# A change to a kernel

A Trainium2 kernel in raw Bass. Each change is traced through the code before it is run; then its result is given, and at the end why.

## The inputs

From the reference program:

~~~python
kernel_name = 'mk_gnn_resnorm_d1_gnn_r8_304728'
_drawn_inputs = setup_inputs
def setup_inputs(seed: int=0):
    np.random.seed(seed)
    _w = jnp.asarray
    def _rec_inputs():
        import jax
        import jax.numpy as jnp
        _gk = jax.random.key(seed)
        x = -0.000202 + 1 * jax.random.normal(jax.random.fold_in(_gk, 1), (12500, 64), jnp.float32)
        src = jax.random.randint(jax.random.fold_in(_gk, 2), (400000,), 0, 12500, jnp.int32)
        dst = jax.random.randint(jax.random.fold_in(_gk, 3), (400000,), 0, 12500, jnp.int32)
        _o = jnp.argsort(dst, stable=True)
        src = src[_o]
        dst = dst[_o]
        edge_attr_16 = 0.000196303 + 1.00016 * jax.random.normal(jax.random.fold_in(_gk, 11), (400000, 16), jnp.float32)
        return (x, src, dst, edge_attr_16)
    x, src, dst, edge_attr_16 = _rec_inputs()
    def _L0_gnn_setup():
        import jax, jax.numpy as jnp
        import numpy as np
        N_NODES = 12500
        N_EDGES = 200000
        HIDDEN = 64
        EDGE_DIM = 16
        key = jax.random.key(seed)
        ks = jax.random.split(key, 9)
        x = jax.random.normal(ks[0], (N_NODES, HIDDEN), dtype=jnp.float32)
        edge_index = jax.random.randint(ks[1], (2, N_EDGES), 0, N_NODES, dtype=jnp.int32)
        edge_attr = jax.random.normal(ks[2], (N_EDGES, EDGE_DIM), dtype=jnp.float32)
        s1 = 1.0 / np.sqrt(HIDDEN * 2 + EDGE_DIM)
        s2 = 1.0 / np.sqrt(HIDDEN)
        s3 = 1.0 / np.sqrt(HIDDEN * 2)
        W1 = jax.random.uniform(ks[3], (HIDDEN * 2 + EDGE_DIM, HIDDEN), jnp.float32, -s1, s1)
        b1 = jax.random.uniform(ks[4], (HIDDEN,), jnp.float32, -s1, s1)
        W2 = jax.random.uniform(ks[5], (HIDDEN, HIDDEN), jnp.float32, -s2, s2)
        b2 = jax.random.uniform(ks[6], (HIDDEN,), jnp.float32, -s2, s2)
        W3 = jax.random.uniform(ks[7], (HIDDEN * 2, HIDDEN), jnp.float32, -s3, s3)
        b3 = jax.random.uniform(ks[8], (HIDDEN,), jnp.float32, -s3, s3)
        return {'x': x, 'edge_index': edge_index, 'edge_attr': edge_attr, 'W1': W1, 'b1': b1, 'W2': W2, 'b2': b2, 'W3': W3, 'b3': b3}
    _L0_gnn_all = _L0_gnn_setup()
    _L0_gnn_in = {k: v for k, v in _L0_gnn_all.items() if k in ('W1', 'b1', 'W2', 'b2', 'W3', 'b3')}
    del _L0_gnn_all
    return {'x': x, 'src': src, 'dst': dst, 'edge_attr_16': edge_attr_16, 'L0_gnn_W1': _L0_gnn_in['W1'], 'L0_gnn_b1': _L0_gnn_in['b1'], 'L0_gnn_W2': _L0_gnn_in['W2'], 'L0_gnn_b2': _L0_gnn_in['b2'], 'L0_gnn_W3': _L0_gnn_in['W3'], 'L0_gnn_b3': _L0_gnn_in['b3']}
def setup_inputs(seed=0):
    import zlib
    import numpy as np
    out = dict(_drawn_inputs(seed))
    spreads = {}
    factors = {}
    for name, (base, spread) in spreads.items():
        noise = np.random.default_rng([zlib.crc32(name.encode()), seed]).standard_normal(out[name].shape)
        drawn = base * np.exp(spread * noise) if base else spread * noise
        out[name] = jnp.asarray(drawn.astype(out[name].dtype))
    for name, factor in factors.items():
        out[name] = (out[name] * factor).astype(out[name].dtype)
    return out
~~~

## The kernel

This version passes the check below. Parts that the changes do not touch are left out, as marked.

~~~python
import concourse.bass as bass
import concourse.mybir as mybir
from contextlib import ExitStack
def gnn_layer(nc, x, src, dst, edge_attr, W1, b1, W2, b2, W3, b3, out):
    F32, I32, F32R = mybir.dt.float32, mybir.dt.int32, mybir.dt.float32r
    ALU, ACT, AX = mybir.AluOpType, mybir.ActivationFunctionType, mybir.AxisListType
    P = 128
    N, H = x.shape
    E, D = edge_attr.shape
    T = 8
    HT = T // 2
    G = P * T
    FULL = E // G
    TT = (E - FULL * G) // P
    assert 0 < TT < T and E == FULL * G + TT * P and 2 * H == P and T * D == P
    NG = FULL + 1
    WIN = P - H - D
    LASTW = N - WIN
    IOTA = slice(WIN, 2 * WIN)
    OH, XS, EA = slice(0, WIN), slice(WIN, WIN + H), slice(WIN + H, P)
    NT = -(-N // P)
    NPAD = NT * P
    N0 = (NT - 1) * P
    NREM = N - N0
    EPS = 1e-5
    C = HT * P
    B = 24
    BODIES = FULL // B
    S = 12
    CH = 8
    RING = 3
    NW = 6
    LEAD = 3
    CHUNKS = FULL // CH
    assert B % S == 0 and B == CH * RING and B % NW == 0 and FULL - CHUNKS * CH < CH - 1 and FULL > BODIES * B
    LT = B * G * N // (E * P)
    LN = LT * P
    PER_GROUP = LN // B
    LOTS = BODIES - 1
    LAST_T = NT - LOTS * LT
    SETTLED = 4
    LOT_READ, LOT_SUM, LOT_ZC, LOT_SILU, LOT_MEAN, LOT_SQ, LOT_STD, LOT_NORM, LOT_STORE = 8, 9, 10, 11, 12, 13, 14, 15, 17
    assert LN % B == 0 and LAST_T == T and LT < T and SETTLED <= LOT_READ
    QF = FULL // P
    QR = FULL - QF * P
    Q = QF + 1
    PER_BODY = 12
    PICKED = T - 1
    PARTS = 2
    HB = C // H
    ROUNDS = 2
    PLACES = ROUNDS * HB
    SETS = -(-NT // PLACES)
    PLACE_MASK = P * (PLACES - 1)
    PIECES = [(r, c) for r in range(ROUNDS) for c in range(SETS) if c * PLACES + r * HB < NT]
    NP = len(PIECES)
    assert P * PLACES * (1 << (SETS - 1).bit_length()) > NPAD and PER_BODY % 2 == 0
    AFTER_SUMS, AFTER_SECOND, AFTER_FIRST = range(3)
    SPOTS = 3 * B
    def spot(piece):
        return piece * SPOTS // (PER_BODY * NP)
    KEY_MASK = sum(P * PLACES << i for i in range((SETS - 1).bit_length())) + P - 1
    BEGUN = [spot(i * NP) for i in range(PER_BODY)]
    HALF = [spot(i * NP + sum(r == 0 for r, _ in PIECES) - 1) for i in range(PER_BODY)]
    ENDED = [spot(i * NP + NP - 1) for i in range(PER_BODY)]
    KEYED = [min(h + 1, e) for h, e in zip(HALF, ENDED)]
    TARGET = [e // 3 + 3 for e in ENDED]
    assert len(set(t % B for t in TARGET)) == PER_BODY and max(TARGET) < B + S
    FIRST_PICK, BODY_OF = min(TARGET), {t % B: i for i, t in enumerate(TARGET)}
    def picked(g):
        i = BODY_OF.get(g % B)
        return i is not None and 0 <= (g - TARGET[i]) // B < BODIES
    def tiles_of(g):
        return TT if g == FULL else T - picked(g)
    def rows_landed(k, v):
        def upto(g):
            return sum(tiles_of(h) for h in range(g % S, g + 1, S))
        if isinstance(k, int):
            return 16 * upto(k * B + v)
        each = upto(2 * B + v) - upto(B + v)
        assert all(upto(q * B + v) == upto(B + v) + (q - 1) * each for q in range(1, BODIES) if q * B + v < FULL)
        return k * (16 * each) + 16 * (upto(B + v) - each)
    ctx = ExitStack()
    with ctx:
        def sb(name, shape, dt=F32):
            return ctx.enter_context(nc.sbuf_tensor(name, shape, dt))
        def pb(name, banks=()):
            return ctx.enter_context(nc.psum_tensor(name, [P, *banks, C], F32))
        def sem(name):
            return ctx.enter_context(nc.semaphore(name))
        node_d = nc.dram_tensor("node_terms", [NPAD, 2 * H], F32, kind="Internal").ap()
        sums = sb("sums", [P, NPAD])
        parts = sb("parts", [P, PARTS, NT, H], F32R)
        edge_in = sb("edge_in", [P, S, T, P])
        src_i = sb("src_i", [P, RING, CH, T], I32)
        dst_i = sb("dst_i", [P, RING, CH, T], I32)
        ea = sb("ea", [P, RING, CH, T * D])
        dst_g = sums[:, 0:Q * G].bitcast(I32).rearrange("p (q e) -> p q e", e=G)
        xs = sums[:, Q * G:Q * G + NT * H].rearrange("p (k f) -> p k f", f=H)
        at_first, at_last = (sums[:, Q * G + NT * H + i * G:Q * G + NT * H + (i + 1) * G] for i in range(2))
        assert (Q + 2) * G + NT * H <= NPAD
        ident = sb("ident", [P, P])
        iota = sb("iota", [P, P])
        ones = sb("ones", [P, P])
        zero_col = sb("zero_col", [P, 1])
        w_in = sb("w_in", [P, NW, H])
        w_dst = sb("w_dst", [P, H])
        w_node = sb("w_node", [P, 2, 2, H])
        b_node = sb("b_node", [P, 2, H])
        w2_bd = sb("w2_bd", [P, P])
        w3a = sb("w3a", [P, H])
        b1_col = sb("b1_col", [P, 1])
        b2_rep = sb("b2_rep", [P, H])
        base_bc = sb("base_bc", [P, Q * P])
        base_i = sb("base_i", [1, Q * P], I32)
        no_node = sb("no_node", [P, T], I32)
        hi = sb("hi", [P, Q])
        lo = sb("lo", [P, Q])
        base_g = sb("base_g", [P, Q])
        base_diag = sb("base_diag", [P, Q, P])
        early = sb("early", [P, Q])
        outside = sb("outside", [P, 2])
        outside_all = sb("outside_all", [2, 1])
        flags_i = sb("flags_i", [2, 1], I32)
        tail_dst = sb("tail_dst", [P, TT], I32)
        tail_ends = sb("tail_ends", [P, 2, TT])
        ends = sb("ends", [P, Q + 1])
        ends_all = sb("ends_all", [P, 1])
        key_of = sb("key_of", [P, SETS])
        place_of = sb("place_of", [P, PLACES])
        find_i = sb("find_i", [P, 2], I32)
        find = sb("find", [P, 2])
        key_diag = sb("key_diag", [P, P])
        hot_place = [sb("hot_place0", [P, 2, HB]), sb("hot_place1", [P, 2, HB], I32)]
        kept = sb("kept", [P, HB, H])
        rows_T = sb("rows_T", [P, 2, SETS, P], F32R)
        dst_rel = sb("dst_rel", [P, 2, T])
        in_T = sb("in_T", [P, 2, C])
        h_T = sb("h_T", [P, C])
        msg = sb("msg", [P, HT, 2, H])
        beyond = sb("beyond", [P, 4, T])
        masked = sb("masked", [P, C])
        every = sb("every", [P, H])
        pair = sb("pair", [P, 2, 2, H])
        lot_T = sb("lot_T", [P, LN])
        y = sb("y", [P, T, H])
        term = sb("term", [P, T, H])
        total = sb("total", [P, T])
        var = sb("var", [P, T])
        rstd = sb("rstd", [P, T])
        tables = sb("tables", [P, 1])
        done_mark = sb("done_mark", [1, 1])
        in_ps = pb("in_ps", (2,))
        z1_ps = pb("z1_ps")
        z2_ps = pb("z2_ps")
        agg_ps = pb("agg_ps")
        pick_ps = [pb("pick_ps0"), pb("pick_ps1")]
        upd_ps = pb("upd_ps")
        s_zeroed = sem("zeroed")
        s_ident = sem("ident_made")
        s_const = sem("iotas_made")
        s_dst_g = sem("dst_g_loaded")
        s_x = sem("x_loaded")
        s_w = sem("weights_loaded")
        s_chk = sem("check_step")
        s_base = sem("base_spread")
        s_out_T = sem("outside_transposed")
        s_flag = sem("general_known")
        s_split = sem("split_step")
        s_xT = sem("x_transposed")
        s_xTc = sem("x_T_copied")
        s_node = sem("node_terms_done")
        s_nodec = sem("node_terms_copied")
        s_noded = [sem("node_terms_stored0"), sem("node_terms_stored1")]
        s_clear = sem("sums_cleared")
        s_src = [sem(f"src_loaded{q}") for q in range(RING)]
        s_dst = [sem(f"dst_loaded{q}") for q in range(RING)]
        s_ea = [sem(f"ea_loaded{q}") for q in range(RING)]
        s_tail = sem("tail_src_loaded")
        s_tail_dst = sem("tail_dst_loaded")
        s_tail_ea = sem("tail_ea_loaded")
        s_win = [sem(f"window_loaded{w}") for w in range(NW)]
        s_xg = [sem(f"x_gathered{s}") for s in range(S)]
        s_eac = sem("ea_placed")
        s_rel = sem("dst_rel_made")
        s_oh = sem("onehot_made")
        s_in_T = sem("edge_in_transposed")
        s_in_c = sem("edge_in_copied")
        s_z1 = sem("z1_done")
        s_h = sem("h_done")
        s_z2 = sem("z2_done")
        s_biased = sem("z2_biased")
        s_msg = sem("messages_done")
        s_cut = sem("tail_cut")
        s_every = sem("tiles_summed")
        s_masked = sem("messages_masked")
        s_other = sem("second_node_summed")
        s_pair = sem("pair_made")
        s_agg = sem("window_summed")
        s_added = sem("window_added")
        s_find = sem("find_step")
        s_diag = sem("key_diag_made")
        s_keys = sem("keys_spread")
        s_rowsT = sem("rows_T_made")
        s_round = sem("round_done")
        s_picked = sem("rows_picked")
        s_row = sem("picked_tile_made")
        a_clear = sem("any_cleared")
        a_load = sem("any_loaded")
        a_gath = [sem("any_x_src_gathered"), sem("any_x_dst_gathered")]
        a_eac = sem("any_ea_placed")
        a_rel = sem("any_dst_rel_made")
        a_T = sem("any_edge_in_transposed")
        a_Tc = sem("any_edge_in_copied")
        a_z1 = sem("any_z1_done")
# ... lines 216 to 223 left out
            def __init__(self, of):
                self.term, self.x = sem(f"{of}_term_loaded"), sem(f"{of}_x_loaded")
                self.read, self.summed, self.z3 = sem(f"{of}_read"), sem(f"{of}_summed"), sem(f"{of}_z3_done")
                self.upd, self.res, self.tot = sem(f"{of}_update_done"), sem(f"{of}_residual_added"), sem(f"{of}_features_summed")
                self.cen, self.sq, self.sqr = sem(f"{of}_centred"), sem(f"{of}_squared"), sem(f"{of}_squares_summed")
                self.var, self.std, self.rstd = sem(f"{of}_variance_done"), sem(f"{of}_std_done"), sem(f"{of}_rstd_done")
                self.norm, self.out = sem(f"{of}_normalised"), sem(f"{of}_stored")
# ... lines 231 to 233 left out
        ANY = 2
        SRC, DST = 0, 1
        REST = CHUNKS * CH
# ... lines 237 to 249 left out
        BANKS = [(k, min(k + HT, NT)) for k in range(0, NT, HT)]
# ... lines 251 to 253 left out
        def row(w):
            return w.rearrange("(a n) -> a n", a=1)
        def column(w):
            return w.rearrange("(n a) -> n a", a=1)
        msg_all = msg[:, :, :, :].rearrange("p c a f -> p (c a f)")
        def done(k, v):
            return k * B + (v + 1)
        def ring(v):
            return v // CH % RING, v % CH
        def loaded(k, v):
            return k * 16 + 16 * (v // B + 1)
        @block.sync
        def _(sp):
            def load_chunk(c, q):
                sp.dma_start(src_i[:, q, :, :], src_c[c]).then_inc(s_src[q], 16)
                sp.dma_start(dst_i[:, q, :, :], dst_c[c]).then_inc(s_dst[q], 16)
                sp.dma_start(ea[:, q, :, :], ea_c[c]).then_inc(s_ea[q], 16)
            def load_rest(q):
                many = FULL - REST
                sp.dma_start(src_i[:, q, 0:many, :], src_r).then_inc(s_src[q], 16)
                sp.dma_start(dst_i[:, q, 0:many, :], dst_r).then_inc(s_dst[q], 16)
                sp.dma_start(ea[:, q, 0:many, :], ea_r).then_inc(s_ea[q], 16)
                sp.dma_start(src_i[:, q, many, 0:TT], src_t).then_inc(s_tail, 16)
                sp.dma_start(dst_i[:, q, many, 0:TT], dst_t).then_inc(s_tail_dst, 16)
                sp.dma_start(dst_i[:, q, many, TT:T], no_node[:, TT:T]).then_inc(s_tail_dst, 16)
                sp.dma_start(ea[:, q, many, 0:TT * D], ea_t).then_inc(s_tail_ea, 16)
# ... lines 280 to 305 left out
            def load_window(g, w):
                at = sp.value_load(base_i[0:1, bass.ds(g, 1)], min_val=0, max_val=LASTW)
                sp.dma_start(w_in[OH, w, :], node_d[bass.ds(at, WIN), 0:H]).then_inc(s_win[w], 16)
            def load_lot(n, b):
                sp.wait_ge(lots.out, n * 16 + 16)
                sp.dma_start(y[:, 0:LT, :], x[bass.ds(b * LN, LN), :].rearrange("(k p) f -> p k f", p=P)).then_inc(lots.x, 16)
                sp.dma_start(term[:, 0:LT, :],
                             node_d[bass.ds(b * LN, LN), H:2 * H].rearrange("(k p) f -> p k f", p=P)).then_inc(lots.term, 16)
            def store_lot(n, b):
                sp.wait_ge(lots.norm, n + 1)
                sp.dma_start(out[bass.ds(b * LN, LN), :].rearrange("(k p) f -> p k f", p=P), y[:, 0:LT, :]).then_inc(lots.out, 16)
            def body(k, with_lot=True, last=False):
                for u in range(B):
                    if with_lot and u == 0:
                        load_lot(k - 1, k - 1)
                    sp.wait_ge(s_z1, done(k, u))
                    load_window(k * B + (u + NW), u % NW)
                    if u % CH == CH - 1:
                        if not last:
                            load_chunk(k * RING + (RING + u // CH), u // CH)
                        elif u < CH:
                            load_rest(u // CH)
                    if with_lot and u == LOT_STORE:
                        store_lot(k - 1, k - 1)
            def redo(first):
                with sp.Fori(0, LOTS) as b:
                    load_lot(b + first, b)
                    store_lot(b + first, b)
                sp.wait_ge(lots.out, 16 * (first + LOTS + 1))
# ... lines 335 to 356 left out
                def load_any(g):
                    sp.dma_start(src_i[:, 0, 0, :], src_v[g]).then_inc(a_load, 16)
                    sp.dma_start(dst_i[:, 0, 0, :], dst_v[g]).then_inc(a_load, 16)
                    sp.dma_start(ea[:, 0, 0, :], ea_v[g]).then_inc(a_load, 16)
# ... lines 361 to 380 left out
        def _(pool):
# ... lines 382 to 393 left out
            def gather(indices, to_slot, tiles, arrived):
                for t in range(tiles):
                    pool.indirect_dma_start(
                        out=edge_in[:, to_slot, t, XS], out_offset=None, in_=x[:, :],
                        in_offset=bass.IndirectOffsetOnAxis(ap=indices[:, t:t + 1], axis=0),
                    ).then_inc(arrived, 16)
            def fill(k, v, tiles):
                q, column_of = ring(v)
                if column_of == 0:
                    pool.wait_ge(s_src[q], loaded(k, v))
                    pool.nop(nofuse=True)
                gather(src_i[:, q, column_of, :], v % S, tiles, s_xg[v % S])
# ... lines 406 to 410 left out
                def refill(k, v, tiles):
                    pool.wait_ge(s_in_T, done(k, v - S))
                    pool.nop(nofuse=True)
                    fill(k, v, tiles)
# ... lines 415 to 424 left out
                def gather_both(tiles):
                    gather(src_i[:, 0, 0, :], SRC, tiles, a_gath[SRC])
                    gather(dst_i[:, 0, 0, :], DST, tiles, a_gath[DST])
# ... lines 428 to 434 left out
        def _(act):
            act.wait_ge(s_zeroed, 2)
            loads = [(w_in[XS, w, :], W1[0:H, :]) for w in range(NW)]
            loads += [(w_in[EA, w, :], W1[2 * H:2 * H + D, :]) for w in range(NW)]
            loads += [(w_dst[XS, :], W1[H:2 * H, :])]
            for a in range(2):
                half = slice(a * H, a * H + H)
# ... lines 442 to 455 left out
            def place_ea(k, v, tail=False):
                q, column_of = ring(v)
                act.wait_ge(s_ea[q], loaded(k, v))
                if tail:
                    act.wait_ge(s_tail_ea, 16)
                nc.scalar.copy(edge_in[:, v % S, :, EA],
                               ea[:, q, column_of, :].rearrange("p (t d) -> p t d", d=D)).then_inc(s_eac, 1)
            def copy_inputs(k, v):
                act.wait_ge(s_in_T, done(k, v))
                nc.scalar.copy(in_T[:, :, :], in_ps[:, :, :]).then_inc(s_in_c, 1)
            def first_silu(k, v):
                act.wait_ge(s_z1, done(k, v))
                nc.scalar.activation(h_T[:, :], z1_ps[:, :], ACT.Silu, bias=b1_col[:, :]).then_inc(s_h, 1)
            def second_silu(k, v):
                act.wait_ge(s_biased, done(k, v))
                nc.scalar.activation(z2_ps[:, :], z2_ps[:, :], ACT.Silu, bias=zero_col[:, :]).then_inc(s_msg, 1)
# ... lines 472 to 474 left out
            def read_lot(n, b):
                nc.scalar.copy(lot_T[:, :], sums[:, bass.ds(b * LN, LN)]).then_inc(lots.read, 1)
            def update(of, n, m):
                act.wait_ge(of.summed, n + 1)
                nc.scalar.activation(term[:, 0:m, :], term[:, 0:m, :], ACT.Silu, bias=zero_col[:, :]).then_inc(of.upd, 1)
            def deviation(of, n, m):
                act.wait_ge(of.var, n + 1)
                nc.scalar.activation(rstd[:, 0:m], var[:, 0:m], ACT.Sqrt).then_inc(of.std, 1)
                nc.scalar.activation(tables[:, :], zero_col[:, :], ACT.Silu, bias=zero_col[:, :])
            def step(k, u, with_lot=False):
                copy_inputs(k, u + 1)
                if not (isinstance(k, int) and k * B + u + LEAD > FULL):
                    place_ea(k, u + LEAD, tail=isinstance(k, int) and k * B + u + LEAD == FULL)
                second_silu(k, u)
                if with_lot and u == LOT_READ:
                    act.wait_ge(s_added, k * B + SETTLED)
                    read_lot(k - 1, k - 1)
                if with_lot and u == LOT_SILU:
                    update(lots, k - 1, LT)
                if with_lot and u == LOT_STD:
                    deviation(lots, k - 1, LT)
                first_silu(k, u + 1)
            def redo(first):
                with act.Fori(0, LOTS) as b:
                    act.wait_ge(s_sums, 1)
                    read_lot(b + first, b)
                    update(lots, b + first, LT)
                    deviation(lots, b + first, LT)
# ... lines 503 to 517 left out
            with act.Else():
                def any_group(g, loaded_to, tiles):
                    act.wait_ge(a_load, loaded_to)
                    nc.scalar.copy(edge_in[:, SRC, 0:tiles, EA],
                                   ea[:, 0, 0, 0:tiles * D].rearrange("p (t d) -> p t d", d=D)).then_inc(a_eac, 1)
                    act.wait_ge(a_z1, g + 1)
                    nc.scalar.activation(h_T[:, :], z1_ps[:, :], ACT.Silu, bias=b1_col[:, :]).then_inc(a_h, 1)
                    act.wait_ge(a_biased, g + 1)
                    nc.scalar.activation(msg_all, msg_all, ACT.Silu, bias=zero_col[:, :]).then_inc(a_msg, 1)
# ... lines 527 to 534 left out
        def _(dve):
            steps = [0]
            def step_of(ins):
                ins.then_inc(s_chk, 1)
                steps[0] += 1
                dve.wait_ge(s_chk, steps[0])
# ... lines 541 to 564 left out
            nc.vector.tensor_sub(early[:, :], early[:, :], base_g[:, :])
            step_of(nc.vector.scalar_tensor_tensor(out=hi[:, :], in0=hi[:, :], scalar=float(1 - WIN), in1=lo[:, :],
                                                   op0=ALU.add, op1=ALU.max))
            nc.vector.tensor_reduce(outside[:, 0:1], hi[:, :], AX.X, ALU.max)
            step_of(nc.vector.tensor_tensor(early[:, :], early[:, :], hi[:, :], ALU.max))
            def at_ends(dst_of, first, last, n, out_of):
                for to, of in ((first, 0), (last, n - 1)):
                    ins = nc.vector.tensor_tensor(to, dst_of, dst_of[:, :, of:of + 1].to_broadcast(dst_of.shape), ALU.is_equal)
                step_of(ins)
                step_of(nc.vector.tensor_tensor(first, first, last, ALU.max))
                return nc.vector.tensor_reduce(out_of, first, AX.XY, ALU.min)
            for q in range(Q):
                step_of(at_ends(dst_g[:, q, :].rearrange("p (r t) -> p r t", t=T), at_first.rearrange("p (r t) -> p r t", t=T),
                                at_last.rearrange("p (r t) -> p r t", t=T), T, ends[:, q:q + 1]))
            step_of(at_ends(tail_dst[:, :].unsqueeze(1), tail_ends[:, 0:1, :], tail_ends[:, 1:2, :], TT, ends[:, Q:Q + 1]))
            step_of(nc.vector.tensor_reduce(ends_all[:, :], ends[:, :], AX.X, ALU.min))
            step_of(nc.vector.tensor_scalar(ends_all[:, :], ends_all[:, :], -1.0, 1.0, ALU.mult, ALU.add))
            step_of(nc.vector.tensor_tensor(outside[:, 0:1], outside[:, 0:1], ends_all[:, :], ALU.max))
            step_of(nc.vector.tensor_reduce(outside[:, 1:2], early[:, :], AX.X, ALU.max))
            dve.wait_ge(s_out_T, 1)
            step_of(nc.vector.tensor_reduce(outside_all[:, :], z2_ps[0:2, 0:P], AX.X, ALU.max))
            dve.wait_ge(s_base, 1)
            nc.vector.tensor_copy(base_bc[:, :], z1_ps[:, 0:Q * P])
            step_of(nc.vector.tensor_copy(base_i[:, :], z1_ps[0:1, 0:Q * P]))
            nc.vector.tensor_scalar(flags_i[:, :], outside_all[:, :], 0.0, None, ALU.is_gt).then_inc(s_flag, 1)
            dve.wait_ge(s_x, 16 * 2)
            dve.wait_ge(s_w, 16 * n_weights)
            for n, (a, b) in enumerate(BANKS):
                first, second = (parts[:, i, a:b, :] for i in range(PARTS))
                nc.vector.tensor_copy(first, xs[:, a:b, :]).then_inc(s_split, 1)
                dve.wait_ge(s_split, n * 2 + 1)
                nc.vector.tensor_sub(second, xs[:, a:b, :], first).then_inc(s_split, 1)
                dve.wait_ge(s_node, n + 1)
                if n >= 2:
                    dve.wait_ge(s_noded[n % 2], 16 * (n // 2))
                nc.vector.tensor_add(staged[n % 2][:, 0:(b - a) * P].rearrange("p (k c) -> p k c", c=P),
                                     pick_ps[n % 2][:, 0:(b - a) * P].rearrange("p (k c) -> p k c", c=P),
                                     b_node[:, :, :].rearrange("p a f -> p (a f)").unsqueeze(1).to_broadcast([P, b - a, P])
                                     ).then_inc(s_nodec, 1)
            dve.wait_ge(s_split, 2 * len(BANKS))
            nc.vector.memset(sums[:, 0:NPAD // 2], 0.0).then_inc(s_clear, 1)
            def window_start(g):
                return dve.value_load(base_i[0:1, bass.ds(g, 1)], min_val=0, max_val=LASTW)
            def prepare(k, v, tail=False):
                q, column_of = ring(v)
                dve.wait_ge(s_dst[q], loaded(k, v))
                if tail:
                    dve.wait_ge(s_tail_dst, 16 * 2)
                nc.vector.tensor_scalar(dst_rel[:, v % 2, :], dst_i[:, q, column_of, :], base_bc[:, bass.ds(k * B + v, 1)], None,
                                        ALU.subtract).then_inc(s_rel, 1)
                dve.wait_ge(s_rel, done(k, v))
                nc.vector.tensor_scalar(beyond[:, v % 4, :], dst_rel[:, v % 2, :], dst_rel[:, v % 2, 0:1], None, ALU.is_gt)
                nc.vector.tensor_tensor(
                    edge_in[:, v % S, :, OH], agg_ps[:, IOTA].unsqueeze(1).to_broadcast([P, T, WIN]),
                    dst_rel[:, v % 2, :].unsqueeze(2).to_broadcast([P, T, WIN]), ALU.is_equal).then_inc(s_oh, 1)
            def bias_z2():
                return nc.vector.tensor_add(msg[:, :, :, :].rearrange("p c a f -> p (c a) f"),
                                            z2_ps[:, :].rearrange("p (k f) -> p k f", f=H),
                                            b2_rep[:, :].unsqueeze(1).to_broadcast([P, T, H]))
            def add_bias(k, v):
                dve.wait_ge(s_z2, done(k, v))
                z2 = z2_ps[:, :].rearrange("p (k f) -> p k f", f=H)
                nc.vector.tensor_add(z2, z2, b2_rep[:, :].unsqueeze(1).to_broadcast([P, T, H])).then_inc(s_biased, 1)
            def pair_messages(k, v, tail=False):
                dve.wait_ge(s_msg, done(k, v))
                if tail:
                    for tile in range(TT, T):
                        at = tile % HT * P + tile // HT * H
                        ins = nc.vector.memset(z2_ps[:, at:at + H], 0.0)
                    ins.then_inc(s_cut, 1)
                    dve.wait_ge(s_cut, 1)
                nc.vector.tensor_reduce(every[:, :], z2_ps[:, :].rearrange("p (k f) -> p f k", f=H),
                                        AX.X, ALU.add).then_inc(s_every, 1)
                nc.vector.tensor_mul(masked[:, :].rearrange("p (c a f) -> p c a f", a=2, f=H),
                                     z2_ps[:, :].rearrange("p (c a f) -> p c a f", a=2, f=H),
                                     beyond[:, v % 4, :].rearrange("p (a c) -> p c a", a=2).unsqueeze(3).to_broadcast([P, HT, 2, H])
                                     ).then_inc(s_masked, 1)
                dve.wait_ge(s_masked, done(k, v))
                nc.vector.tensor_reduce(pair[:, v % 2, 1, :], masked[:, :].rearrange("p (k f) -> p f k", f=H),
                                        AX.X, ALU.add).then_inc(s_other, 1)
                dve.wait_ge(s_every, done(k, v))
                dve.wait_ge(s_other, done(k, v))
                nc.vector.tensor_sub(pair[:, v % 2, 0, :], every[:, :], pair[:, v % 2, 1, :]).then_inc(s_pair, 1)
            def add_messages(k, v):
                at = window_start(k * B + v)
                dve.wait_ge(s_agg, done(k, v))
                window = sums[:, bass.ds(at, WIN)]
                nc.vector.tensor_add(window, window, agg_ps[:, OH]).then_inc(s_added, 1)
            def find_rows(k, i):
                v = TARGET[i % PER_BODY] + i // PER_BODY * B
                n = k * PER_BODY + i
                q, column_of = ring(v)
                dve.wait_ge(s_src[q], loaded(k, v))
                of = src_i[:, q, column_of, PICKED:PICKED + 1]
                nc.vector.tensor_scalar(find_i[:, 0:1], of, KEY_MASK, None, ALU.bitwise_and).then_inc(s_find, 1)
                nc.vector.tensor_scalar(find_i[:, 1:2], of, PLACE_MASK, None, ALU.bitwise_and).then_inc(s_find, 1)
                dve.wait_ge(s_find, n * 3 + 2)
                nc.vector.tensor_copy(find[:, :], find_i[:, :]).then_inc(s_find, 1)
                dve.wait_ge(s_find, n * 3 + 3)
                nc.vector.tensor_scalar(key_diag[:, :], ident[:, :], find[:, 0:1], None, ALU.mult).then_inc(s_diag, 1)
                for r in range(ROUNDS):
                    nc.vector.tensor_tensor(hot_place[r][:, i % 2, :], place_of[:, r * HB:r * HB + HB],
                                            find[:, 1:2].to_broadcast([P, HB]), ALU.is_equal)
            def make_rows(k, i):
                n = k * PER_BODY + i
                dve.wait_ge(s_keys, n + 1)
                nc.vector.tensor_tensor(rows_T[:, i % 2, :, :], pick_ps[0][:, 0:P].unsqueeze(1).to_broadcast([P, SETS, P]),
                                        key_of[:, :].unsqueeze(2).to_broadcast([P, SETS, P]), ALU.is_equal).then_inc(s_rowsT, 1)
            def pick(k, i, r):
                n = k * PER_BODY + i
                dve.wait_ge(s_round, n * ROUNDS + (r + 1))
                rows = pick_ps[r][:, :].rearrange("p (k f) -> p k f", f=H)
                hot = hot_place[r][:, i % 2, :].unsqueeze(2).to_broadcast([P, HB, H])
                if r == 0:
                    nc.vector.tensor_mul(kept[:, :, :], rows, hot).then_inc(s_picked, 1)
                else:
                    dve.wait_ge(s_picked, n * ROUNDS + 1)
                    dve.nop(nofuse=True)
                    nc.vector.copy_predicated(kept[:, :, :], hot, rows).then_inc(s_picked, 1)
            def place_rows(k, i):
                n = k * PER_BODY + i
                dve.wait_ge(s_picked, n * ROUNDS + ROUNDS)
                nc.vector.tensor_reduce(edge_in[:, TARGET[i] % S, PICKED, XS], kept[:, :, :].rearrange("p k f -> p f k"),
                                        AX.X, ALU.add).then_inc(s_row, 1)
            def beside(k, u, place):
                for i in range(PER_BODY):
                    if HALF[i] == 3 * u + place:
                        pick(k, i, 0)
                    if ENDED[i] == 3 * u + place:
                        pick(k, i, 1)
                        place_rows(k, i)
                    if BEGUN[i] == 3 * u + place:
                        find_rows(k, i + 1)
                    if KEYED[i] == 3 * u + place:
                        make_rows(k, i + 1)
            dve.wait_ge(s_clear, 2)
            dve.wait_ge(s_flag, 1)
            general = dve.value_load(flags_i[0:1, 0:1], min_val=0, max_val=1)
            late = dve.value_load(flags_i[1:2, 0:1], min_val=0, max_val=1)
            def add_term(of, n, m):
                dve.wait_ge(of.z3, n + 1)
                dve.wait_ge(of.term, n * 16 + 16)
                nc.vector.tensor_add(term[:, 0:m, :], term[:, 0:m, :],
                                     upd_ps[:, 0:m * H].rearrange("p (k f) -> p k f", f=H)).then_inc(of.summed, 1)
            def mean(of, n, m, x_loaded):
                dve.wait_ge(of.upd, n + 1)
                dve.wait_ge(of.x, x_loaded)
                nc.vector.tensor_add(y[:, 0:m, :], y[:, 0:m, :], term[:, 0:m, :]).then_inc(of.res, 1)
                dve.wait_ge(of.res, n + 1)
                nc.vector.tensor_reduce(total[:, 0:m], y[:, 0:m, :], AX.X, ALU.add).then_inc(of.tot, 1)
            def squares(of, n, m):
                dve.wait_ge(of.tot, n + 1)
                nc.vector.scalar_tensor_tensor(out=y[:, 0:m, :], in0=total[:, 0:m].unsqueeze(2).to_broadcast([P, m, H]),
                                               scalar=-1.0 / H, in1=y[:, 0:m, :], op0=ALU.mult, op1=ALU.add).then_inc(of.cen, 1)
                dve.wait_ge(of.cen, n + 1)
                nc.vector.tensor_mul(term[:, 0:m, :], y[:, 0:m, :], y[:, 0:m, :]).then_inc(of.sq, 1)
            def variance(of, n, m):
                dve.wait_ge(of.sq, n + 1)
                nc.vector.tensor_reduce(var[:, 0:m], term[:, 0:m, :], AX.X, ALU.add).then_inc(of.sqr, 1)
                dve.wait_ge(of.sqr, n + 1)
                nc.vector.tensor_scalar(var[:, 0:m], var[:, 0:m], 1.0 / H, EPS, ALU.mult, ALU.add).then_inc(of.var, 1)
            def normalise(of, n, m):
                dve.wait_ge(of.std, n + 1)
                nc.vector.reciprocal(rstd[:, 0:m], rstd[:, 0:m]).then_inc(of.rstd, 1)
                dve.wait_ge(of.rstd, n + 1)
                nc.vector.tensor_mul(y[:, 0:m, :], y[:, 0:m, :],
                                     rstd[:, 0:m].unsqueeze(2).to_broadcast([P, m, H])).then_inc(of.norm, 1)
            def step(k, u, first=False, with_picks=True, with_lot=False):
                if with_lot and u == LOT_READ + 1:
                    dve.wait_ge(lots.read, k)
                if not (first and u == 0):
                    add_messages(k, u - 1)
                if with_picks:
                    beside(k, u, AFTER_SUMS)
                add_bias(k, u)
                at = u + LEAD
                if not (isinstance(k, int) and k * B + at > FULL):
                    prepare(k, at, tail=isinstance(k, int) and k * B + at == FULL)
                if with_picks:
                    beside(k, u, AFTER_SECOND)
                if with_lot and u == LOT_ZC:
                    add_term(lots, k - 1, LT)
                if with_lot and u == LOT_MEAN:
                    mean(lots, k - 1, LT, k * 16)
                if with_lot and u == LOT_SQ:
                    squares(lots, k - 1, LT)
                if with_lot and u == LOT_SQ + 1:
                    variance(lots, k - 1, LT)
                if with_lot and u == LOT_NORM:
                    normalise(lots, k - 1, LT)
                pair_messages(k, u)
                if with_picks:
                    beside(k, u, AFTER_FIRST)
            def redo(first):
                with dve.Fori(0, LOTS) as b:
                    add_term(lots, b + first, LT)
                    mean(lots, b + first, LT, (b + first) * 16 + 16)
                    squares(lots, b + first, LT)
                    variance(lots, b + first, LT)
                    normalise(lots, b + first, LT)
# ... lines 765 to 786 left out
            with dve.Else():
                any_tiles = edge_in[:, ANY, :, :]
                def any_group(g, loaded_to, tiles):
                    if tiles < T:
# ... lines 791 to 811 left out
                for s in range(S):
                    dve.wait_ge(s_xg[s], 16 * tiles_of(s))
                nc.vector.memset(edge_in[:, SRC:DST + 1, :, :], 0.0).then_inc(a_clear, 1)
                with dve.Fori(0, FULL) as g:
                    any_group(g, g * 48 + 48, T)
# ... lines 817 to 826 left out
        def _(pe):
            pe.wait_ge(s_ident, 2)
            pe.wait_ge(s_chk, 2)
            nc.tensor.matmul(z1_ps[:, 0:Q * P], ones[:, :], base_diag[:, :, :].rearrange("p q c -> p (q c)"),
                             start=True, stop=True).then_inc(s_base, 1)
            pe.wait_ge(s_chk, 9 + 3 * (Q + 1))
            nc.tensor.transpose(z2_ps[0:2, 0:P], outside[:, :], ident[:, :]).then_inc(s_out_T, 1)
            pe.wait_ge(s_x, 16 * 2)
            pe.wait_ge(s_w, 16 * n_weights)
            for n in range(len(BANKS) + 1):
                if n < len(BANKS):
                    a, b = BANKS[n]
                    if n >= 2:
                        pe.wait_ge(s_xTc, n - 1)
                    for j in range((b - a) // 2):
                        last = nc.tensor.transpose(in_ps[:, n % 2, j * P:(j + 1) * P],
                                                   xs[:, a + 2 * j:a + 2 * j + 2, :].rearrange("p k f -> p (k f)"), ident[:, :])
                    last.then_inc(s_xT, 1)
                if n:
                    a, b = BANKS[n - 1]
                    pe.wait_ge(s_xTc, n)
                    if n >= 3:
                        pe.wait_ge(s_nodec, n - 2)
                    for j in range((b - a) // 2):
                        last = nc.tensor.matmul(pick_ps[(n - 1) % 2][:, j * 2 * P:(j + 1) * 2 * P],
                                                in_T[:, (n - 1) % 2, j * P:(j + 1) * P],
                                                w_node[:, :, :, :].rearrange("p a b f -> p (a b f)"), start=True, stop=True)
                    last.then_inc(s_node, 1)
            pe.wait_ge(s_nodec, len(BANKS))
            pe.wait_ge(s_flag, 1)
            def transpose_tiles(s):
                for t in range(T):
                    last = nc.tensor.transpose(in_ps[:, t // HT, t % HT * P:(t % HT + 1) * P],
                                               edge_in[:, s, t, :], ident[:, :])
                return last
            def transpose_inputs(k, v):
                pe.wait_ge(s_oh, done(k, v))
                pe.wait_ge(s_eac, done(k, v))
                pe.wait_ge(s_xg[v % S], rows_landed(k, v))
                i = BODY_OF.get(v % B)
                if i is not None and (not isinstance(k, int) or picked(k * B + v)):
                    pe.wait_ge(s_row, (k + (v - TARGET[i]) // B) * PER_BODY + (i + 1))
                transpose_tiles(v % S).then_inc(s_in_T, 1)
            def first_layer(k, v):
                pe.wait_ge(s_win[v % NW], k * (16 * (B // NW)) + 16 * (v // NW + 1))
                pe.wait_ge(s_in_c, done(k, v))
                nc.tensor.matmul(z1_ps[0:H, :], w_in[:, v % NW, :], in_T[:, 0, :], start=True, stop=True)
                nc.tensor.matmul(z1_ps[H:P, :], w_in[:, v % NW, :], in_T[:, 1, :], start=True, stop=True).then_inc(s_z1, 1)
            def by_edges():
                for c in range(HT):
                    last = nc.tensor.matmul(z2_ps[:, c * P:(c + 1) * P], h_T[:, c * P:(c + 1) * P], w2_bd[:, :],
                                            start=True, stop=True)
                return last
            def second_layer(k, v):
                pe.wait_ge(s_h, done(k, v))
                by_edges().then_inc(s_z2, 1)
            def sum_messages(k, v, tail=False):
                pe.wait_ge(s_pair, done(k, v))
                for i, tile in ((0, 0), (1, TT - 1 if tail else T - 1)):
                    last = nc.tensor.matmul(agg_ps[i * H:(i + 1) * H, OH], pair[:, v % 2, i, :], edge_in[:, v % S, tile, OH],
                                            start=True, stop=True)
                last.then_inc(s_agg, 1)
            def spread_keys(k, i):
                n = k * PER_BODY + i
                if not (isinstance(k, int) and n == 0):
                    pe.wait_ge(s_picked, n * ROUNDS - 1)
                pe.wait_ge(s_diag, n + 1)
                nc.tensor.matmul(pick_ps[0][:, 0:P], ones[:, :], key_diag[:, :], start=True, stop=True).then_inc(s_keys, 1)
            def pick_piece(k, i, piece):
                n = k * PER_BODY + i
                r, c = PIECES[piece]
                a = c * PLACES + r * HB
                b = min(NT, a + HB)
                if piece == 0:
                    pe.wait_ge(s_rowsT, n + 1)
                done_with = (r, c + 1) not in PIECES
                for j in range(PARTS):
                    last = nc.tensor.matmul(pick_ps[r][:, 0:(b - a) * H], rows_T[:, i % 2, c, :],
                                            parts[:, j, a:b, :].rearrange("p k f -> p (k f)"),
                                            start=(c == 0 and j == 0), stop=(done_with and j == PARTS - 1))
                if done_with:
                    last.then_inc(s_round, 1)
            def beside(k, u, place):
                for piece in range(PER_BODY * NP):
                    if spot(piece) == 3 * u + place:
                        pick_piece(k, piece // NP, piece % NP)
                for i in range(PER_BODY):
                    if KEYED[i] == 3 * u + place:
                        spread_keys(k, i + 1)
            general = pe.value_load(flags_i[0:1, 0:1], min_val=0, max_val=1)
            late = pe.value_load(flags_i[1:2, 0:1], min_val=0, max_val=1)
            def update(of, n, m, lot):
                for t in range(m):
                    last = nc.tensor.matmul(upd_ps[:, t * H:(t + 1) * H], lot[:, t * P:(t + 1) * P], w3a[:, :],
                                            start=True, stop=True)
                last.then_inc(of.z3, 1)
            def step(k, u, first=False, with_picks=True, with_lot=False):
                transpose_inputs(k, u + 1)
                if not (first and u == 0):
                    sum_messages(k, u - 1)
                if with_picks:
                    beside(k, u, AFTER_SUMS)
                second_layer(k, u)
                if with_picks:
                    beside(k, u, AFTER_SECOND)
                if with_lot and u == LOT_SUM:
                    pe.wait_ge(lots.read, k)
                    update(lots, k - 1, LT, lot_T)
                first_layer(k, u + 1)
                if with_picks:
                    beside(k, u, AFTER_FIRST)
            def redo(first):
                with pe.Fori(0, LOTS) as b:
                    pe.wait_ge(lots.read, b + (first + 1))
                    update(lots, b + first, LT, lot_T)
                pe.wait_ge(lots.summed, first + LOTS)
            with pe.If(general == 0):
                spread_keys(0, 0)
                transpose_inputs(0, 0)
                first_layer(0, 0)
                for u in range(B):
                    step(0, u, first=True)
                with pe.Fori(1, BODIES) as k:
                    for u in range(B):
                        step(k, u, with_lot=True)
                for u in range(FULL - BODIES * B):
                    step(BODIES, u, with_picks=False)
                sum_messages(0, FULL - 1)
                second_layer(0, FULL)
                sum_messages(0, FULL, tail=True)
                pe.wait_ge(lots.summed, LOTS)
                with pe.If(late == 1):
                    redo(LOTS)
            with pe.Else():
                def any_group(g, gathered):
                    pe.wait_ge(a_eac, g + 1)
                    for ends, w in ((SRC, w_in[:, 0, :]), (DST, w_dst[:, :])):
                        pe.wait_ge(a_gath[ends], gathered)
                        transpose_tiles(ends).then_inc(a_T, 1)
                        pe.wait_ge(a_Tc, g * 2 + (ends + 1))
                        for half in range(2):
                            last = nc.tensor.matmul(z1_ps[half * H:(half + 1) * H, :], w, in_T[:, half, :],
                                                    start=(ends == SRC), stop=(ends == DST))
                    last.then_inc(a_z1, 1)
                    pe.wait_ge(a_h, g + 1)
                    by_edges().then_inc(a_z2, 1)
                    pe.wait_ge(a_msg, g + 1)
                    pe.nop(nofuse=True)
                    with pe.Fori(0, NT) as k:
                        pe.wait_ge(a_oh, g * NT + k + 1)
                        for t in range(T):
                            last = nc.tensor.matmul(agg_ps[H:P, 0:P], msg[:, t % HT, t // HT, :], edge_in[:, ANY, t, :],
                                                    start=(t == 0), stop=(t == T - 1))
                        last.then_inc(a_agg, 1)
# ... lines 981 to 986 left out
_INS = ["x", "src", "dst", "edge_attr_16", "L0_gnn_W1", "L0_gnn_b1", "L0_gnn_W2", "L0_gnn_b2", "L0_gnn_W3", "L0_gnn_b3"]
def kernel(**inputs):
# ... lines 989 to 994 left out
    for name in _INS:
        a = _np.ascontiguousarray(inputs[name])
        arrays[f"in_{name}_dram"] = a
        args.append(nc.dram_tensor(f"in_{name}_dram", a.shape, _mybir.dt.from_np(a.dtype), kind="ExternalInput").ap())
    out = nc.dram_tensor("out_0_dram", inputs["x"].shape, _mybir.dt.float32, kind="ExternalOutput").ap()
# ... lines 1000 to 1003 left out
~~~

## The check

Each version is built for the chip and then run in the instruction-level simulator with its race detector on. The run must end, and the outputs must be finite and agree with the reference within bounds. A version can fail by a data race, a semaphore race, a deadlock, NaN or inf, wrong values, a read of memory that it has not written, or a refusal by the build. The simulator fills memory that was never written with NaN and refuses most reads of bytes that still belong to an earlier tile.

## Change 1, to the kernel above

~~~diff
--- before.py
+++ after.py
@@ -44,7 +44,7 @@
     QF = FULL // P
     QR = FULL - QF * P
     Q = QF + 1
-    PER_BODY = 12
+    PER_BODY = 16
     PICKED = T - 1
     PARTS = 2
     HB = C // H
@@ -132,14 +132,14 @@
         find = sb("find", [P, 2])
         key_diag = sb("key_diag", [P, P])
         hot_place = [sb("hot_place0", [P, 2, HB]), sb("hot_place1", [P, 2, HB], I32)]
-        kept = sb("kept", [P, HB, H])
+        kept = sb("kept", [P, H, HB])
         rows_T = sb("rows_T", [P, 2, SETS, P], F32R)
         dst_rel = sb("dst_rel", [P, 2, T])
         in_T = sb("in_T", [P, 2, C])
         h_T = sb("h_T", [P, C])
         msg = sb("msg", [P, HT, 2, H])
         beyond = sb("beyond", [P, 4, T])
-        masked = sb("masked", [P, C])
+        masked = sb("masked", [P, H, T])
         every = sb("every", [P, H])
         pair = sb("pair", [P, 2, 2, H])
         lot_T = sb("lot_T", [P, LN])
@@ -635,12 +635,12 @@
                     dve.wait_ge(s_cut, 1)
                 nc.vector.tensor_reduce(every[:, :], z2_ps[:, :].rearrange("p (k f) -> p f k", f=H),
                                         AX.X, ALU.add).then_inc(s_every, 1)
-                nc.vector.tensor_mul(masked[:, :].rearrange("p (c a f) -> p c a f", a=2, f=H),
+                nc.vector.tensor_mul(masked[:, :, :].rearrange("p f (c a) -> p c a f", a=2),
                                      z2_ps[:, :].rearrange("p (c a f) -> p c a f", a=2, f=H),
                                      beyond[:, v % 4, :].rearrange("p (a c) -> p c a", a=2).unsqueeze(3).to_broadcast([P, HT, 2, H])
                                      ).then_inc(s_masked, 1)
                 dve.wait_ge(s_masked, done(k, v))
-                nc.vector.tensor_reduce(pair[:, v % 2, 1, :], masked[:, :].rearrange("p (k f) -> p f k", f=H),
+                nc.vector.tensor_reduce(pair[:, v % 2, 1, :], masked[:, :, :],
                                         AX.X, ALU.add).then_inc(s_other, 1)
                 dve.wait_ge(s_every, done(k, v))
                 dve.wait_ge(s_other, done(k, v))
@@ -675,16 +675,17 @@
                 dve.wait_ge(s_round, n * ROUNDS + (r + 1))
                 rows = pick_ps[r][:, :].rearrange("p (k f) -> p k f", f=H)
                 hot = hot_place[r][:, i % 2, :].unsqueeze(2).to_broadcast([P, HB, H])
+                kept_rows = kept[:, :, :].rearrange("p f k -> p k f")
                 if r == 0:
-                    nc.vector.tensor_mul(kept[:, :, :], rows, hot).then_inc(s_picked, 1)
+                    nc.vector.tensor_mul(kept_rows, rows, hot).then_inc(s_picked, 1)
                 else:
                     dve.wait_ge(s_picked, n * ROUNDS + 1)
                     dve.nop(nofuse=True)
-                    nc.vector.copy_predicated(kept[:, :, :], hot, rows).then_inc(s_picked, 1)
+                    nc.vector.copy_predicated(kept_rows, hot, rows).then_inc(s_picked, 1)
             def place_rows(k, i):
                 n = k * PER_BODY + i
                 dve.wait_ge(s_picked, n * ROUNDS + ROUNDS)
-                nc.vector.tensor_reduce(edge_in[:, TARGET[i] % S, PICKED, XS], kept[:, :, :].rearrange("p k f -> p f k"),
+                nc.vector.tensor_reduce(edge_in[:, TARGET[i] % S, PICKED, XS], kept[:, :, :],
                                         AX.X, ALU.add).then_inc(s_row, 1)
             def beside(k, u, place):
                 for i in range(PER_BODY):
@@ -899,6 +900,8 @@
                 b = min(NT, a + HB)
                 if piece == 0:
                     pe.wait_ge(s_rowsT, n + 1)
+                if (r, c) == (1, 0) and not (isinstance(k, int) and n == 0):
+                    pe.wait_ge(s_picked, n * ROUNDS)
                 done_with = (r, c + 1) not in PIECES
                 for j in range(PARTS):
                     last = nc.tensor.matmul(pick_ps[r][:, 0:(b - a) * H], rows_T[:, i % 2, c, :],
~~~

### Trace

1. Hunks in order.
 - `PER_BODY` goes 12 to 16. It moves `spot`, BEGUN, HALF, ENDED, KEYED, TARGET, `picked`, `tiles_of`, `rows_landed` and every count `n = k * PER_BODY + i`.
 - `kept` becomes [P, H, HB] and `masked` becomes [P, H, T]. Both stay at 512 fp32 per partition, so space is unchanged.
 - `pair_messages` writes `masked` through "p f (c a) -> p c a f" and reduces it directly.
 - `pick` writes `kept_rows`, and `place_rows` reduces `kept` directly.
 - `pick_piece` gains a wait on `s_picked` before the first matmul into `pick_ps[1]`.

2. Constants. FULL = 390, TT = 5, BODIES = 16, NT = 98, HB = 8, PLACES = 16, SETS = 7. Round 0 has 7 pieces and round 1 has 6 (c = 6 would start at 104), so NP = 13. SPOTS = 72 and `spot(p) = p*72//208`. With i = 2m or 2m+1:
 - BEGUN = 9m, 9m+4.
 - HALF = 9m+2, 9m+6.
 - KEYED = 9m+3, 9m+7.
 - ENDED = 9m+4, 9m+8.
 - TARGET = 3m+4, 3m+5, giving 4, 5, 7, 8, ... 22, 23, 25, 26.

 Modulo 24 the last two are 1 and 2. All 16 values are distinct, and max 26 < 36. The assert holds, and FIRST_PICK is still 4.

3. Do the gather counts remain periodic? Targets 25 and 26 do not cover groups 1 and 2 of body 0, since (1-25)//24 = -1, so those gather 8 tiles. Slot 1, v = 1: groups 1, 13, 25 give 8+7+7 = 22, and `each` is groups 37 and 49, or 14. Every later q adds 14. v = 24 is group 0 mod 24, never picked. The inner assert of `rows_landed` holds. Groups 385 and 386 have quotient 15 and are picked; 388 and 389 have quotient 16 and are not. The Pool loop that passes `tiles` is left out. The printed helpers agree with each other.

4. Does the transpose of a picked group wait for the right row? In `transpose_inputs`, v = 1 symbolic waits for (k-1)*16+15, the increment of body k-1's i = 14. At k = 16 that is 255, and v = 2 gives 256. Total `s_row` increments are 16*16 = 256. Body 0, v = 4 waits for 1, made at spot 4 (step 1), while PE asks in step 3. Reachable.

5. Two events now share a spot: ENDED[0] = BEGUN[1] = 4. The DVE loop visits i = 0 first: `pick(k,0,1)`, `place_rows`, then `find_rows(k,2)`. The latter overwrites `hot_place[..][:, 0]`, whose last reader is that `copy_predicated`. `place_rows` has already waited `s_picked` for its completion. In the reverse order this would be a fault; the loop order closes it. ENDED[1] = 8 precedes BEGUN[2] = 9. Across the body edge, 71 precedes 0.

6. PE at spot 4 runs pieces 12, 13, 14. Piece 12 ends round 1 of i = 0. Piece 13 opens i = 1 in `pick_ps[0]`. Could it overwrite data DVE still reads? It waits `s_rowsT >= 2`; that `make_rows` followed `s_keys`, and `spread_keys(0,1)` waited `s_picked >= 1`, which is `pick(0,0,0)` done. `make_rows` reads the bank before incrementing. No conflict in `pick_ps[0]`.

7. `pick_ps[1]`: piece 7 is (1, 0), at spots 9m+2 and 9m+6. For n = 1 the new wait is `s_picked >= 2`, met by the round 1 pick at DVE spot 4; PE asks at spot 6. For k = 1, i = 0 it is 32, met at spot 71 of body 0, asked at spot 2 of body 1. n = 0 is skipped. The increment always comes from an earlier spot, so no cycle, and the bank is free when `start` is issued.

8. `spread_keys` deadlock? Body k, i = 15: HALF = 69, KEYED = 70, ENDED = 71. `spread_keys(k,16)` waits 2(16k+16)-1 = 32k+31, produced at 69. Its `s_diag` comes from BEGUN[15] = 67. `make_rows` waits `s_keys` at 70, after which piece 0 of the next body has its rows. Within each step both engines keep the same three places, and the step's other waits (`s_pair` for u-1, `s_h`, `s_agg` for u-1) refer to work in front of that place. A middle trip, i = 7: BEGUN 31, HALF 33, KEYED 34, ENDED 35; the same order.

9. Buffers reused sooner. `key_diag`: rewritten by `find_rows` at BEGUN[i+1] (4 after 3, 9 after 7), and `make_rows` has waited `s_keys` first. `rows_T[(i+1)%2]`: rewritten at KEYED[i], after DVE waited `s_round` for item i-1 at ENDED[i-1]. `hot_place` for i+1 is written before `s_rowsT`, which gates `s_round`, so its read is ordered by the in-order DVE queue plus that chain. `kept`: the next `tensor_mul` at HALF follows the reduce with a `pair_messages` in between, where DVE waits `s_masked`, `s_every` and `s_other`, raised by its own instructions behind the reduce.

10. Source indices. `find_rows` for i = 16 reads v = 28, ring slot 0, column 4. At k = 15 `loaded` is 240+32 = 272, and slot 0 receives 16 chunks plus the rest load, 17*16 = 272. Column 4 is below the 6 loaded. The earliest look-ahead is 6 groups, while chunk reloads run about two chunks ahead. An overwrite follows z1 of the chunk's last group, which follows `s_row` for its picked groups.

11. `place_rows` writes slot TARGET % 12, tile 7, columns XS, three groups ahead. The slot's previous group is nine steps back, transposed and summed before DVE's `s_agg` wait for u-1. `prepare` writes OH only and ACT writes EA only. Disjoint.

12. Layouts. `masked`: index k = c*2+a on both sides; z2 order is (c a f), so the reduce over T sums the same eight values in the same order. The output has three free dims with steps 2, 1, 8 elements, no more dims than `beyond` already needs. `kept_rows` is [8 step 1, 64 step 8] in SBUF at fp32; the PSUM input remains one tensor and the mask stays I32. The reduce gives [P, 64] for XS. Every element of both buffers is written before reading.

13. Other users of `masked` or `kept`: `staged` and part of `any_group` are defined in left-out lines. If one slices `masked` as two-dimensional, the build would break; nothing printed shows that.

14. Weighing. No fault found. The riskiest new access is the earlier rewrite of `pick_ps[1]`, closed by `pe.wait_ge(s_picked, n * ROUNDS)`; next is the shared spot, closed by the loop order in `beside`. The remaining doubt is unseen uses of the reshaped buffers and the Pool loop. The forecast is a pass.

Verdict before the run: it passes the check (chance of passing: 80 in 100).

### Result

The version passed the check. It also gave the right result on a Trainium2 chip.

## Why change 1 passed

A near version failed with a data race:

~~~text
PsumBankConflict: PSUM bank conflict (core 0): PE WRITE(pick_ps1) and the earlier DVE READ(pick_ps1) both use PSUM bank 6, partitions 0-31, and nothing orders them: the earlier instruction is DVE instruction #191 and engine PE is only synchronized with DVE instructions through #190.
Prior Instruction I-4308 : DVE CopyPredicated out=[dt.float32@kept_set:[[512, 128], [1, 8], [8, 64]]] in=[dt.int32@hot_place1_set+8:[[16, 128], [1, 8], [0, 64]], dt.float32@pick_ps1_set:[[512, 128], [1, 512]]]  update:S[rows_picked]++1
[cut]
~~~

From that version to this one:

~~~diff
--- before.py
+++ after.py
@@ -901,4 +901,6 @@
                 if piece == 0:
                     pe.wait_ge(s_rowsT, n + 1)
+                if (r, c) == (1, 0) and not (isinstance(k, int) and n == 0):
+                    pe.wait_ge(s_picked, n * ROUNDS)
                 done_with = (r, c + 1) not in PIECES
                 for j in range(PARTS):
~~~

The weakest place is the reuse of `pick_ps[1]` after `PER_BODY = 16`. A picked row set ends at spots 9m+4 and 9m+8. The first round 1 matmul of the next set comes at 9m+6 and 9m+11.

After 9m+4 the DVE still runs `pair_messages` of that step, and PE waits `s_pair` for it before 9m+6. After 9m+8 nothing similar exists: that step's `pair_messages` is already behind, `make_rows` ran at 9m+7, and `spread_keys` waits only `n * ROUNDS - 1`, the round 0 pick. `pe.wait_ge(s_picked, n * ROUNDS)` adds the round 1 pick.

The near version lacks exactly this wait. Its message names `CopyPredicated` reading `pick_ps1` (DVE #191) against a PE write, with PE synchronized only through #190. The operand `hot_place1_set+8` is an odd set, as the 9m+8 case requires. #190 is likely the subtraction that raises `s_pair`.

With `PER_BODY = 12` the previous set ends at 6i-1 and the piece comes at 6i+3, so `sum_messages` waits on a later `s_pair` in between.

The deciding rule, from the message and the PSUM page: two engines must not touch one bank and quadrant without an order.

The trace in hindsight. The forecast was right. Step 7 decided it: it placed piece (1, 0) at 9m+2 and 9m+6 and closed the bank with `s_picked >= 2` and `32`. Its first example, n = 1, was already ordered by `s_pair`; its second, k = 1, i = 0, is of the kind that needs the new wait. Recounted spots, targets and semaphore values agree. Step 13 rested on left-out lines (`staged`, `any_group`), and step 3 left the Pool loop unseen; the pass settles that the build accepts the reshaped buffers and that the exercised gather counts agree. Whether the general branch ran is not shown.

To carry over. When a denser schedule reuses a PSUM bank sooner, find for each reuse the wait that covers the last reader, and check both parities of the item, since a wait that covers one spacing may fall before the reader in the other.
